# A change to a kernel

A Trainium2 kernel in Tile for eight cores. Each change is traced through the code before it is run; then its result is given, and at the end why.

## The inputs

From the reference program:

~~~python
kernel_name = 'mk_adaln_d1_jaxref_r8_ba7110'
~~~

The reference program's inputs, by name, type and shape, before any split over the cores:

~~~text
L0_attn_x: bfloat16 [1, 2048, 128]
L0_attn_w_qkv: bfloat16 [128, 16, 192]
L0_attn_w_out: bfloat16 [16, 64, 128]
L0_ffn_Wr: bfloat16 [8, 128]
L0_ffn_br: bfloat16 [8]
L0_ffn_W1: bfloat16 [8, 512, 128]
L0_ffn_b1: bfloat16 [8, 512]
L0_ffn_W2: bfloat16 [8, 128, 512]
L0_ffn_b2: bfloat16 [8, 128]
L0_c: bfloat16 [1, 128]
L0_wmod: bfloat16 [128, 768]
~~~

## The kernel

This version passes the check below. Lines that stand in the diff are not repeated here, as marked.

~~~python
# ... lines 1 to 4 stand in the diff
F32 = mybir.dt.float32
BF = mybir.dt.bfloat16
ALU = mybir.AluOpType
ACT = mybir.ActivationFunctionType
AX = mybir.AxisListType
ET = mybir.EngineType
# ... lines 11 to 21 stand in the diff
        "L0_ffn_W2": (SHARD8, None, None),
    }
def kernel(tc, ins, outs):
    nc = tc.nc
    x = ins["L0_attn_x"]
    wqkv = ins["L0_attn_w_qkv"]
    wout = ins["L0_attn_w_out"]
    Wr, br = ins["L0_ffn_Wr"], ins["L0_ffn_br"]
    W1, b1, W2, b2 = ins["L0_ffn_W1"], ins["L0_ffn_b1"], ins["L0_ffn_W2"], ins["L0_ffn_b2"]
    c_in, wmod = ins["L0_c"], ins["L0_wmod"]
    out = outs[0]
    NP = len(PIECES)
    with (
        tc.sbuf_pool(name="const", bufs=1) as cp,
        tc.sbuf_pool(name="work", bufs=2) as wp,
        tc.sbuf_pool(name="probs", bufs=4) as pp,
        tc.psum_pool(name="psS", bufs=2) as psS,
        tc.psum_pool(name="psO", bufs=1) as psO,
        tc.psum_pool(name="psM", bufs=2) as psM,
# ... lines 41 to 255 stand in the diff
            kd = q0 // 128
            segs = [(kd + i, i, n - 128 * i) for i in range(n // 128)] + [(j, 0, n) for j in range(kd)]
# ... lines 258 to 268 stand in the diff
        for ci, (q0, n) in enumerate(QCHUNKS):
            us = chunk_units(q0, n)
            for ui, (u, used) in enumerate(us):
                steps.append((ci, u, used, ui == 0, ui == len(us) - 1))
        S, P, ACC = {}, {}, {}
        def qk(i):
            ci, u, used, _, _ = steps[i]
            s = psS.tile([128, 2, 512], F32, name="s", tag="S")
            for (j, so, t0, w) in u:
                for h in range(2):
                    hs = slice(h * 64, h * 64 + 64)
                    q0 = QCHUNKS[ci][0] + t0 * 128
                    nc.tensor.matmul(s[:, h, so:so + w], lhsT=kT[hs, j * 128:(j + 1) * 128],
                                     rhs=qT[hs, q0:q0 + w], start=True, stop=True)
            S[i] = s
        def ex(i):
            ci, u, used, _, _ = steps[i]
            p = pp.tile([128, 2, 512], BF, name="p", tag="p")
            nc.scalar.activation(p[:, :, 0:used], S[i][:, :, 0:used], ACT.Exp, scale=0.125)
            for (j, so, t0, w) in u:
                if j >= QCHUNKS[ci][0] // 128:
                    nc.gpsimd.affine_select(out=p[:, :, so:so + 128], in_=p[:, :, so:so + 128],
                                            compare_op=ALU.is_ge, fill=0.0, base=0,
                                            pattern=[[0, 2], [1, 128]], channel_multiplier=-1)
            P[i] = p
        def pv(i):
            ci, u, used, fst, lst = steps[i]
            nt = QCHUNKS[ci][1] // 128
            if fst:
                ACC[ci] = [psO.tile([128, 4, 65], F32, name=f"acc{h}", tag=f"acc{h}") for h in range(2)]
            acc = ACC[ci]
            mms = [(j, so + (t - t0) * 128, t, h) for (j, so, t0, w) in u for t in range(t0, nt) for h in range(2)]
            for k, (j, o, t, h) in enumerate(mms):
                nc.tensor.matmul(acc[h][:, t, :], lhsT=P[i][:, h, o:o + 128], rhs=v[:, j, h, :],
                                 start=fst and k < 2, stop=lst and k >= len(mms) - 2, skip_group_check=True)
        def normalise(ci):
            q0, n = QCHUNKS[ci]
# ... lines 306 to 315 stand in the diff
            nt = n // 128
            pst = psM.tile([128, 4, 128], BF, name="psto", tag="m")
            for t in range(nt):
# ... lines 319 to 340 stand in the diff
            mv = wp.tile([128, 2], F32, name="mv2", tag="mv2")
            rs = wp.tile([128, 1], F32, name="rs2", tag="rs2")
            nc.vector.bn_stats(st[0:m, :], x2[0:m, :])
            nc.vector.bn_aggr(mv[0:m, :], st[0:m, :])
            if tail:
                nc.scalar.activation(rs[0:m, :], mv[0:m, 1:2], ACT.Ln, bias=epsc[0:m, :])
# ... lines 347 to 393 stand in the diff
            nc.vector.scalar_tensor_tensor(out=sc[0:m, :], in0=lg[0:m, :], scalar=mx[0:m, 0:1], in1=desc8[0:m, :],
                                           op0=ALU.is_ge, op1=ALU.mult)
# ... lines 396 to 480 stand in the diff
~~~

## The check

Each version is built for the chip and then run in the instruction-level simulator with its race detector on. The run must end, and the outputs must be finite and agree with the reference within bounds. A version can fail by a data race, a semaphore race, a deadlock, NaN or inf, wrong values, a read of memory that it has not written, or a refusal by the build. The simulator fills memory that was never written with NaN and refuses most reads of bytes that still belong to an earlier tile. Tile gives a tile its slot at its first write; tiles of one tag take their slots in the order in which the code first writes them, while other ready work may be reordered; a deadlock over slots is found when the kernel is built.

## Change 1, to the kernel above

~~~diff
--- before.py
+++ after.py
@@ -1,4 +1,3 @@
-from collections import deque
 import concourse.bass as bass
 import concourse.tile as tile
 from concourse import mybir
@@ -11,11 +10,10 @@
 GROUPS = [list(range(8))]
 SHARD8 = ("core_a", "core_b", "hbm")
 T = 2048
-CH = 512
-NCH = T // CH
 EPS = 1e-5
-QCHUNKS = [(0, 512), (512, 512), (1024, 512), (1536, 512)]
-PIECES = [(0, 1024), (1024, 1024)]
+QCHUNKS = [(0, 512), (512, 512), (1024, 512), (1536, 256), (1792, 256)]
+PIECES = [(0, 1024), (1024, 512), (1536, 512)]
+WC = 1032
 def input_shard_spec():
     return {
         "L0_ffn_W1": (SHARD8, None, None),
@@ -41,215 +39,195 @@
         tc.manual_schedule(engines={ET.PE, ET.DVE, ET.Activation, ET.Pool, ET.SP}),
     ):
         nc.scalar.preload_act_table_set("natural_log_exp_and_others")
-        wall = cp.tile([128, 8, 1024], BF, name="wall")
+        hall = cp.tile([128, 8, 192], BF, name="hall")
+        wall = cp.tile([128, 8, WC], BF, name="wall")
         orecv = [cp.tile([128, 8, n // 8], BF, name=f"orecv{i}") for i, (_, n) in enumerate(PIECES)]
         yrecv = [cp.tile([n // 8, 8, 128], BF, name=f"yrecv{i}") for i, (_, n) in enumerate(PIECES)]
-        xs = [cp.tile([128, 4, 128], BF, name=f"xs{c}") for c in range(NCH)]
-        xv = x[0].rearrange("(c p t) e -> c p t e", c=NCH, p=128)
+        xs0 = cp.tile([128, 4, 128], BF, name="xs0")
+        xo1 = cp.tile([64, 128], BF, name="xo1")
+        xo2 = cp.tile([128, 128], BF, name="xo2")
         cT = cp.tile([128, 1], BF, name="cT")
         wm = cp.tile([128, 768], BF, name="wm")
         wqn = cp.tile([128, 2, 3, 64], BF, name="wqn")
-        nc.sync.dma_start(out=xs[0][:], in_=xv[0])
+        nc.sync.dma_start(out=xs0[:], in_=x[0, 0:512, :].rearrange("(p t) e -> p t e", t=4))
         nc.scalar.dma_start(out=cT[:], in_=c_in.rearrange("o p -> p o"))
-        nc.sync.dma_start(out=wm[:], in_=wmod[:, :])
         pid_act = nc.scalar.partition_id()
         nc.scalar.dma_start(out=wqn[:].rearrange("e h s d -> e h (s d)"), in_=wqkv[:, bass.ds(pid_act * 2, 2), :])
-        for c in range(1, NCH):
-            nc.sync.dma_start(out=xs[c][:], in_=xv[c])
+        pid_sp = nc.sync.partition_id()
+        nc.sync.dma_start(out=xo2[:], in_=x[0, bass.ds(pid_sp * 128 + 1024, 128), :])
+        nc.sync.dma_start(out=xo1[:], in_=x[0, bass.ds(pid_sp * 64 + 512, 64), :])
+        nc.sync.dma_start(out=wm[:], in_=wmod[:, :])
         w1n = cp.tile([128, 4, 128], BF, name="w1n")
         nc.sync.dma_start(out=w1n[:], in_=W1[0].rearrange("(c p) d -> p c d", p=128))
         w2n = cp.tile([128, 512], BF, name="w2n")
         nc.sync.dma_start(out=w2n[:], in_=W2[0])
+        b1o = cp.tile([128, 4], BF, name="b1o")
+        b2o = cp.tile([128, 1], BF, name="b2o")
+        with nc.allow_non_contiguous_dma(reason="one small bias vector, loaded once"):
+            nc.sync.dma_start(out=b1o[:], in_=b1[bass.ds(pid_sp, 1), :].rearrange("o (c p) -> p (o c)", p=128))
+            nc.sync.dma_start(out=b2o[:], in_=b2[bass.ds(pid_sp, 1), :].rearrange("o p -> p o"))
         wo = cp.tile([128, 8, 128], BF, name="wo")
         nc.sync.dma_start(out=wo[:], in_=wout.rearrange("(r h) d e -> (h d) r e", h=2))
-        b1n = cp.tile([32, 128], BF, name="b1n")
-        nc.sync.dma_start(out=b1n[:], in_=b1.rearrange("e (c p) -> (e c) p", p=128))
+        b1z = cp.tile([128, 128], BF, name="b1z")
+        nc.sync.dma_start(out=b1z[0:32, :], in_=b1.rearrange("e (c p) -> (e c) p", p=128))
         wrn = cp.tile([8, 128], BF, name="wrn")
         nc.sync.dma_start(out=wrn[:], in_=Wr[:, :])
         brn = cp.tile([1, 8], BF, name="brn")
         nc.sync.dma_start(out=brn[:], in_=br[:].unsqueeze(0))
-        b2n = cp.tile([1, 8, 128], BF, name="b2n")
-        nc.sync.dma_start(out=b2n[:], in_=b2[:, :].unsqueeze(0))
-        pid_sp = nc.sync.partition_id()
+        b2n = cp.tile([8, 128], BF, name="b2n")
+        nc.sync.dma_start(out=b2n[:], in_=b2[:, :])
         xown = []
         for i, (t0, n) in enumerate(PIECES):
             t = cp.tile([n // 8, 128], BF, name=f"xown{i}")
             nc.sync.dma_start(out=t[:], in_=x[0, bass.ds(pid_sp * (n // 8) + t0, n // 8), :])
             xown.append(t)
+        zer = cp.tile([128, 512], BF, name="zer")
+        nc.vector.memset(zer[:], 0.0)
         epsc = cp.tile([128, 1], F32, name="epsc")
         nc.vector.memset(epsc[:], EPS)
-        mhalf = cp.tile([128, 4], F32, name="mhalf")
+        mhalf = cp.tile([128, 1], F32, name="mhalf")
         nc.vector.memset(mhalf[:], -0.5)
+        onesf = cp.tile([128, 128], F32, name="onesf")
+        nc.vector.memset(onesf[:], 1.0)
+        v = cp.tile([128, 16, 2, 65], BF, name="v")
+        nc.vector.memset(v[:, :, :, 64:65], 1.0)
         identf = cp.tile([128, 128], F32, name="identf")
-        nc.gpsimd.memset(identf[:], 1.0)
-        nc.gpsimd.affine_select(out=identf[:], in_=identf[:], compare_op=ALU.is_equal, fill=0.0,
+        nc.gpsimd.affine_select(out=identf[:], in_=onesf[:], compare_op=ALU.is_equal, fill=0.0,
                                 base=0, pattern=[[1, 128]], channel_multiplier=-1)
         ident = cp.tile([128, 128], BF, name="ident")
         nc.gpsimd.tensor_copy(ident[:], identf[:])
-        v = cp.tile([128, 16, 2, 65], BF, name="v")
-        nc.gpsimd.memset(v[:, :, :, 64:65], 1.0)
-        onesf = cp.tile([128, 128], F32, name="onesf")
-        nc.gpsimd.memset(onesf[:], 1.0)
-        onerow = cp.tile([128, 128], BF, name="onerow")
-        nc.gpsimd.memset(onerow[:], 0.0)
-        nc.gpsimd.memset(onerow[0:1, :], 1.0)
-        desc8 = cp.tile([128, 8], F32, name="desc8")
-        for e in range(8):
-            nc.gpsimd.memset(desc8[:, e:e + 1], float(8 - e))
-        b2g = cp.tile([128, 8, 128], BF, name="b2g")
-        nc.gpsimd.memset(b2g[:], 0.0)
         wq = cp.tile([128, 3, 2, 64], BF, name="wq")
         mod = cp.tile([128, 6], F32, name="mod")
         sc1 = cp.tile([128, 2], F32, name="sc1")
         gate = cp.tile([128, 2], F32, name="gate")
-        def modulation():
-            sg = cp.tile([128, 1], F32, name="sg")
-            nc.scalar.activation(sg[:], cT[:], ACT.Exp, scale=-1.0)
-            nc.vector.tensor_scalar_add(sg[:], sg[:], 1.0)
-            nc.vector.reciprocal(sg[:], sg[:])
-            sil = cp.tile([128, 1], F32, name="sil")
-            nc.vector.tensor_mul(sil[:], sg[:], cT[:])
-            sil2 = cp.tile([128, 2], BF, name="sil2")
-            nc.vector.tensor_copy(sil2[:, 0:1], sil[:])
-            nc.vector.tensor_sub(sil2[:, 1:2], sil[:], sil2[:, 0:1])
-            psm = psM.tile([128, 6, 2], F32, name="psmod", tag="m")
-            for j in range(6):
-                nc.tensor.matmul(psm[:, j, :], lhsT=wm[:, j * 128:(j + 1) * 128], rhs=sil2[:], start=True, stop=True)
-            yield
-            mod2 = cp.tile([128, 6, 2], F32, name="mod2")
-            nc.vector.tensor_copy(mod2[:], psm[:])
-            nc.vector.tensor_add(mod[:], mod2[:, :, 0], mod2[:, :, 1])
-            nc.vector.tensor_scalar_add(sc1[:], mod[:, 1::3], 1.0)
-            yield
+        sg = cp.tile([128, 1], F32, name="sg")
+        sil = cp.tile([128, 1], F32, name="sil")
+        sil2 = cp.tile([128, 2], BF, name="sil2")
+        def warm(k, cols=512):
+            w = psS.tile([128, 2, 512], F32, name="warm", tag="S")
+            for j in range(k):
+                nc.tensor.matmul(w[:, j % 2, 0:cols], lhsT=zer[:, 0:128], rhs=zer[:, 0:cols], start=True, stop=True)
+        def gates():
             gmag = cp.tile([128, 2], F32, name="gmag")
             gsgn = cp.tile([128, 2], F32, name="gsgn")
             nc.vector.scalar_tensor_tensor(out=gmag[:], in0=mod[:, 2::3], scalar=-1.0, in1=mod[:, 2::3],
                                            op0=ALU.mult, op1=ALU.max)
+            nc.vector.tensor_scalar(gsgn[:], mod[:, 2::3], 0.0, 2.0, op0=ALU.is_ge, op1=ALU.mult)
             nc.vector.tensor_scalar_max(gmag[:], gmag[:], 0.25)
-            nc.vector.tensor_scalar(gsgn[:], mod[:, 2::3], 0.0, 2.0, op0=ALU.is_ge, op1=ALU.mult)
             nc.vector.scalar_tensor_tensor(out=gate[:], in0=gsgn[:], scalar=-1.0, in1=gmag[:],
                                            op0=ALU.add, op1=ALU.mult)
         qT = cp.tile([128, T], BF, name="qT")
         kT = cp.tile([128, T], BF, name="kT")
-        ln = {}
-        def ln_stats(c, on_act):
-            st = wp.tile([128, 4, 6], F32, name="st", tag="st")
-            mv = wp.tile([128, 4, 2], F32, name="mv", tag="mv")
-            rs = wp.tile([128, 4], F32, name="rs", tag="rs")
-            for t in range(4):
-                nc.vector.bn_stats(st[:, t, :], xs[c][:, t, :])
-            for t in range(4):
-                nc.vector.bn_aggr(mv[:, t, :], st[:, t, :])
-            if on_act:
-                nc.scalar.activation(rs[:], mv[:, :, 1], ACT.Ln, bias=epsc[:])
-                nc.scalar.activation(rs[:], rs[:], ACT.Exp, scale=-0.5)
-            else:
-                vr = wp.tile([128, 4], F32, name="vr", tag="vr")
-                nc.vector.tensor_scalar_add(vr[:], mv[:, :, 1], EPS)
-                nc.gpsimd.tensor_tensor(out=rs[:], in0=vr[:], in1=mhalf[:], op=ALU.pow)
-            ln[c] = (mv, rs)
+        h0 = cp.tile([128, 512], BF, name="h0")
+        hown = cp.tile([128, 192], BF, name="hown")
+        def hsrc(c):
+            if c == 0:
+                return h0[:], [h0[:, t * 128:(t + 1) * 128] for t in range(4)]
+            if c == 1:
+                return hall[:, :, 0:64], [hall[:, 2 * t:2 * t + 2, 0:64] for t in range(4)]
+            r0 = 4 * (c - 2)
+            return hall[:, r0:r0 + 4, 64:192], [hall[:, r0 + t, 64:192] for t in range(4)]
         def evac(eng, o, i):
             if eng == "a":
                 nc.scalar.copy(o, i)
             else:
                 nc.vector.tensor_copy(o, i)
-        def qkv(c, early, engs="vvvv"):
-            mv, rs = ln[c]
-            xn = wp.tile([128, 4, 128], BF, name="xn", tag="xn")
-            if early:
-                nm = wp.tile([128, 4], F32, name="nm", tag="nm")
-                nc.vector.scalar_tensor_tensor(out=nm[:], in0=mv[:, :, 0], scalar=-1.0, in1=rs[:], op0=ALU.mult, op1=ALU.mult)
-            for t in range(4):
-                if early and t >= 2:
-                    nc.scalar.activation(xn[:, t, :], xs[c][:, t, :], ACT.Identity, bias=nm[:, t:t + 1], scale=rs[:, t:t + 1])
-                else:
-                    nc.vector.tensor_scalar(xn[:, t, :], xs[c][:, t, :], mv[:, t, 0:1], rs[:, t:t + 1],
-                                            op0=ALU.subtract, op1=ALU.mult)
-            yield
-            pst = psM.tile([128, 4, 128], BF, name="pst", tag="m")
-            for t in range(4):
-                nc.tensor.transpose(pst[:, t, :], xn[:, t, :], ident[:])
-            yield
-            hT = wp.tile([128, 512], BF, name="hT", tag="hT")
-            ho = hT[:].rearrange("e (p t) -> e t p", t=4)
-            if engs[0] == "a":
-                nc.scalar.activation(ho, pst[:], ACT.Identity, bias=mod[:, 0:1], scale=sc1[:, 0:1])
-            else:
-                nc.vector.tensor_scalar(ho, pst[:], sc1[:, 0:1], mod[:, 0:1], op0=ALU.mult, op1=ALU.add)
-            yield
-            cs = slice(c * CH, (c + 1) * CH)
-            for w, dst in ((1, kT), (0, qT)):
-                ps = psM.tile([128, 512], F32, name="psqk", tag="m")
-                nc.tensor.matmul(ps[:], lhsT=wq[:, w, :, :].rearrange("e h d -> e (h d)"), rhs=hT[:], start=True, stop=True)
-                evac(engs[1 + w], dst[:, cs], ps[:])
-                yield
+        def kq_mm(c, w):
+            ps = psM.tile([128, 512], F32, name="psqk", tag="m")
+            nc.tensor.matmul(ps[:], lhsT=wq[:, w, :, :].rearrange("e h d -> e (h d)"), rhs=hsrc(c)[0], start=True, stop=True)
+            return ps
+        def v_mm(c):
             psv = psM.tile([128, 4, 2, 64], F32, name="psv", tag="m")
             for t in range(4):
-                nc.tensor.matmul(psv[:, t, :, :].rearrange("p h d -> p (h d)"), lhsT=hT[:, t * 128:(t + 1) * 128],
+                nc.tensor.matmul(psv[:, t, :, :].rearrange("p h d -> p (h d)"), lhsT=hsrc(c)[1][t],
                                  rhs=wq[:, 2, :, :].rearrange("e h d -> e (h d)"), start=True, stop=True)
-            yield
-            evac(engs[3], v[:, c * 4:(c + 1) * 4, :, 0:64], psv[:])
-        def ln_qkv(c):
-            ln_stats(c, False)
-            yield
-            yield
-            yield from qkv(c, False)
-        wown = cp.tile([128, 1024], BF, name="wown")
+            return psv
+        def kqv(c, engs="vvv"):
+            cs = slice(c * 512, (c + 1) * 512)
+            ps = kq_mm(c, 1)
+            yield
+            evac(engs[0], kT[:, cs], ps[:])
+            ps = kq_mm(c, 0)
+            yield
+            evac(engs[1], qT[:, cs], ps[:])
+            ps = v_mm(c)
+            yield
+            evac(engs[2], v[:, c * 4:(c + 1) * 4, :, 0:64], ps[:])
+        wown = cp.tile([128, WC], BF, name="wown")
         w2g = cp.tile([128, 512], BF, name="w2g")
-        b1T = cp.tile([128, 32], F32, name="b1T")
+        nb1T = cp.tile([128, 32], F32, name="nb1T")
         wrT = cp.tile([128, 8], F32, name="wrT")
         wog = cp.tile([128, 8, 128], BF, name="wog")
         brB = cp.tile([128, 8], F32, name="brB")
-        gB = [cp.tile([128, 128], F32, name=f"gB{g}") for g in range(2)]
+        gB = cp.tile([128, 2, 128], F32, name="gB")
+        b2z = cp.tile([128, 128], BF, name="b2z")
+        cz = cp.tile([128, 128], BF, name="cz")
+        desc8 = cp.tile([128, 8], F32, name="desc8")
+        def late_constants():
+            nc.gpsimd.memset(b1z[32:64, :], 0.0)
+            nc.gpsimd.memset(b1z[64:128, :], 0.0)
+            nc.gpsimd.memset(b2z[:], 0.0)
+            nc.gpsimd.memset(cz[:], 0.0)
+            nc.gpsimd.memset(wown[:, 1024:WC], 0.0)
+            for e in range(8):
+                nc.gpsimd.memset(desc8[:, e:e + 1], float(8 - e))
         def weights(cc):
-            nc.gpsimd.tensor_scalar_mul(w2g[:], w2n[:], gate[:, 1:2])
+            nc.vector.tensor_scalar_mul(w2g[:], w2n[:], gate[:, 1:2])
             psw = psM.tile([128, 4, 128], BF, name="psw1", tag="m")
             for k in range(4):
                 nc.tensor.transpose(psw[:, k, :], w1n[:, k, :], ident[:])
             yield
             nc.vector.tensor_copy(wown[:, 0:512], psw[:].rearrange("p a b -> p (a b)"))
-            yield
             psw = psM.tile([128, 4, 128], BF, name="psw2", tag="m")
             for k in range(4):
                 nc.tensor.transpose(psw[:, k, :], w2g[:, k * 128:(k + 1) * 128], ident[:])
             yield
             nc.vector.tensor_copy(wown[:, 512:1024], psw[:].rearrange("p a b -> p (a b)"))
             yield
+            psc = psM.tile([128, 1], F32, name="psc", tag="m")
+            for k in range(4):
+                nc.tensor.matmul(psc[:], lhsT=wown[:, 512 + k * 128:512 + (k + 1) * 128], rhs=b1o[:, k:k + 1],
+                                 start=(k == 0), stop=(k == 3))
+            yield
+            nc.vector.scalar_tensor_tensor(out=wown[:, 1024:1025], in0=b2o[:], scalar=gate[:, 1:2], in1=psc[:],
+                                           op0=ALU.mult, op1=ALU.add)
+            yield
             inc = cc.remote_dma_broadcast_einops(wall[:], wown[:], remote_sem=cc.sems[0], repeat="R p f -> S p R f")
             cc.wait_inc(cc.sems[0], inc, acquire=[wall[:]])
-            yield
         def tables():
             dgs = []
             for g in range(2):
                 dg = wp.tile([128, 128], F32, name="dg", tag="dg")
-                nc.vector.tensor_scalar_mul(dg[:], identf[:], gate[:, g:g + 1])
+                nc.gpsimd.tensor_scalar_mul(dg[:], identf[:], gate[:, g:g + 1])
                 dgs.append(dg)
             yield
+            yield
+            psg = psM.tile([128, 2, 128], F32, name="psg", tag="m")
             for g in range(2):
-                psg = psM.tile([128, 128], F32, name="psg", tag="m")
-                nc.tensor.matmul(psg[:], lhsT=onesf[:], rhs=dgs[g][:], start=True, stop=True)
-                yield
-                nc.vector.tensor_copy(gB[g][:], psg[:])
-                yield
-            nc.gpsimd.tensor_tensor(out=wog[:], in0=wo[:], in1=gB[0][:].unsqueeze(1).to_broadcast([128, 8, 128]),
+                nc.tensor.matmul(psg[:, g, :], lhsT=onesf[:], rhs=dgs[g][:], start=True, stop=True)
+            yield
+            nc.vector.tensor_copy(gB[:], psg[:])
+            psb = psM.tile([128, 64], BF, name="psb", tag="m")
+            nc.tensor.transpose(psb[:, 0:32], b1z[0:32, :], ident[0:32, 0:32])
+            nc.tensor.transpose(psb[:, 32:40], wrn[:], ident[0:8, 0:8])
+            yield
+            nc.gpsimd.tensor_tensor(out=b2z[0:8, :], in0=b2n[:], in1=gB[0:8, 1, :], op=ALU.mult)
+            nc.gpsimd.tensor_tensor(out=wog[:], in0=wo[:], in1=gB[:, 0, :].unsqueeze(1).to_broadcast([128, 8, 128]),
                                     op=ALU.mult)
-            psb = psM.tile([128, 64], BF, name="psb", tag="m")
-            nc.tensor.transpose(psb[:, 0:32], b1n[:], ident[0:32, 0:32])
-            yield
-            nc.vector.tensor_copy(b1T[:], psb[:, 0:32])
-            psb = psM.tile([128, 64], BF, name="psb2", tag="m")
-            nc.tensor.transpose(psb[:, 0:8], wrn[:], ident[0:8, 0:8])
-            yield
-            nc.vector.tensor_copy(wrT[:], psb[:, 0:8])
+            nc.vector.tensor_scalar_mul(nb1T[:], psb[:, 0:32], -1.0)
+            nc.vector.tensor_copy(wrT[:], psb[:, 32:40])
             brf = cp.tile([1, 8], F32, name="brf")
             nc.vector.tensor_copy(brf[:], brn[:])
-            nc.vector.tensor_tensor(out=b2g[0:1, :, :], in0=b2n[:],
-                                    in1=gB[1][0:1, :].unsqueeze(1).to_broadcast([1, 8, 128]), op=ALU.mult)
             yield
             psr = psM.tile([128, 8], F32, name="psbr", tag="m")
             nc.tensor.matmul(psr[:], lhsT=onesf[0:1, :], rhs=brf[:], start=True, stop=True)
             yield
             nc.vector.tensor_copy(brB[:], psr[:])
+        def constants_T():
+            pst = psM.tile([8, 128], BF, name="pscz", tag="m")
+            nc.tensor.transpose(pst[:], wall[:, :, 1024], ident[:])
+            yield
+            nc.vector.tensor_copy(cz[0:8, :], pst[:])
         rinv = cp.tile([128, 16, 2], F32, name="rinv")
         oT = cp.tile([128, T], BF, name="oT")
         def chunk_units(q0, n):
@@ -258,11 +236,11 @@
             units = []
             while segs:
                 u, used = [], 0
-                for sg in list(segs):
-                    if used + sg[2] <= 512:
-                        u.append((sg[0], used, sg[1], sg[2]))
-                        used += sg[2]
-                        segs.remove(sg)
+                for sg_ in list(segs):
+                    if used + sg_[2] <= 512:
+                        u.append((sg_[0], used, sg_[1], sg_[2]))
+                        used += sg_[2]
+                        segs.remove(sg_)
                 units.append((u, used))
             return units
         steps = []
@@ -306,10 +284,10 @@
             nt, k0 = n // 128, q0 // 128
             on = wp.tile([128, 4, 2, 64], BF, name="on", tag="on")
             for h in range(2):
-                ri = rinv[:, k0:k0 + nt, h]
-                nc.vector.reciprocal(ri, ACC[ci][h][:, 0:nt, 64])
+                nc.vector.reciprocal(rinv[:, k0:k0 + nt, h], ACC[ci][h][:, 0:nt, 64])
+            for h in range(2):
                 nc.vector.tensor_tensor(out=on[:, 0:nt, h, :], in0=ACC[ci][h][:, 0:nt, 0:64],
-                                        in1=ri.unsqueeze(2).to_broadcast([128, nt, 64]), op=ALU.mult)
+                                        in1=rinv[:, k0:k0 + nt, h].unsqueeze(2).to_broadcast([128, nt, 64]), op=ALU.mult)
             return on
         def out_T(ci, on):
             q0, n = QCHUNKS[ci]
@@ -319,22 +297,26 @@
                 nc.tensor.transpose(pst[:, t, :], on[:, t, :, :].rearrange("p h d -> p (h d)"), ident[:])
             yield
             nc.vector.tensor_copy(oT[:, q0:q0 + n], pst[:, 0:nt, :].rearrange("p t q -> p (t q)"))
-            yield
-        def piece(cc, i, tail):
+        def a2a(cc, i):
             t0, n = PIECES[i]
-            m = n // 8
             inc = cc.remote_dma_broadcast_einops(
                 orecv[i][:], oT[:, t0:t0 + n].rearrange("p (s f) -> p s f", s=8),
                 remote_sem=cc.sems[1 + 2 * i], rearrange="R p S f -> S p R f")
             cc.wait_inc(cc.sems[1 + 2 * i], inc, acquire=[orecv[i][:]])
-            yield
-            yield
-            psx = psM.tile([128, 128], F32, name="psx", tag="m")
-            for r in range(8):
+        def result(cc, i, y):
+            m = PIECES[i][1] // 8
+            inc = cc.remote_dma_broadcast_einops(yrecv[i][:], y[0:m, :], remote_sem=cc.sems[2 + 2 * i],
+                                                 repeat="R p e -> S p R e")
+            cc.wait_inc(cc.sems[2 + 2 * i], inc, acquire=[yrecv[i][:]])
+        def store(i):
+            t0, n = PIECES[i]
+            return nc.sync.dma_start(out=out[0, t0:t0 + n, :].rearrange("(r p) e -> p r e", r=8), in_=yrecv[i][:])
+        def outproj(i, psx, rs_):
+            m = PIECES[i][1] // 8
+            for r in rs_:
                 nc.tensor.matmul(psx[0:m, :], lhsT=orecv[i][:, r, :], rhs=wog[:, r, :], start=(r == 0), stop=(r == 7))
-                if r == 3:
-                    yield
-            yield
+        def ln2_stats(i, psx, tail):
+            m = PIECES[i][1] // 8
             x2 = wp.tile([128, 128], F32, name="x2", tag="x2")
             nc.vector.tensor_add(x2[0:m, :], psx[0:m, :], xown[i][:])
             st = wp.tile([128, 6], F32, name="st2", tag="st2")
@@ -347,47 +329,16 @@
                 nc.scalar.activation(rs[0:m, :], rs[0:m, :], ACT.Exp, scale=-0.5)
             else:
                 vr = wp.tile([128, 1], F32, name="vr2", tag="vr2")
-                nc.vector.tensor_scalar_add(vr[0:m, :], mv[0:m, 1:2], EPS)
+                nc.gpsimd.tensor_scalar_add(vr[0:m, :], mv[0:m, 1:2], EPS)
                 nc.gpsimd.tensor_tensor(out=rs[0:m, :], in0=vr[0:m, :], in1=mhalf[0:m, 0:1], op=ALU.pow)
-            yield
+            return x2, mv, rs
+        def ln2_norm(m, x2, mv, rs):
             xn = wp.tile([128, 128], F32, name="xn2", tag="xn2")
             nc.vector.tensor_scalar(xn[0:m, :], x2[0:m, :], mv[0:m, 0:1], rs[0:m, 0:1], op0=ALU.subtract, op1=ALU.mult)
-            yield
-            pst = psM.tile([128, 128], F32, name="pst2", tag="m")
-            nc.tensor.transpose(pst[:, 0:m], xn[0:m, :], identf[0:m, 0:m])
-            yield
-            h2 = wp.tile([128, 128], BF, name="h2", tag="h2")
-            nc.vector.tensor_scalar(h2[:, 0:m], pst[:, 0:m], sc1[:, 1:2], mod[:, 3:4], op0=ALU.mult, op1=ALU.add)
-            h2f = wp.tile([128, 128], F32, name="h2f", tag="h2f")
-            nc.vector.tensor_scalar(h2f[:, 0:m], pst[:, 0:m], sc1[:, 1:2], mod[:, 3:4], op0=ALU.mult, op1=ALU.add)
-            yield
-            def zmm(e):
-                if tail:
-                    zt = psS.tile([128, 2, 512], F32, name="ztail", tag="S")[:, 0, :].rearrange("p (k t) -> p k t", k=4)
-                else:
-                    zt = psM.tile([128, 4, 128], F32, name="psz", tag="m")
-                for k in range(4):
-                    nc.tensor.matmul(zt[:, k, 0:m], lhsT=wall[:, e, k * 128:(k + 1) * 128], rhs=h2[:, 0:m],
-                                     start=True, stop=True)
-                return zt
-            def relu(e, zt):
-                hz = wp.tile([128, 4, 128], BF, name="hz", tag="hz")
-                for k in range(4):
-                    bb = b1T[:, e * 4 + k:e * 4 + k + 1]
-                    if tail and k >= 2:
-                        nc.scalar.activation(hz[:, k, 0:m], zt[:, k, 0:m], ACT.Relu, bias=bb)
-                    else:
-                        nc.vector.tensor_scalar(hz[:, k, 0:m], zt[:, k, 0:m], bb, 0.0, op0=ALU.add, op1=ALU.max)
-                return hz
-            psl = psM.tile([128, 8], F32, name="psl", tag="m")
-            nc.tensor.matmul(psl[0:m, :], lhsT=h2f[:, 0:m], rhs=wrT[:], start=True, stop=True)
-            zt = zmm(0)
-            yield
+            return xn
+        def route(m, psl):
             lg = wp.tile([128, 8], F32, name="lg", tag="lg")
             nc.vector.tensor_add(lg[0:m, :], psl[0:m, :], brB[0:m, :])
-            hz = relu(0, zt)
-            zt = zmm(1)
-            yield
             mx = wp.tile([128, 2], F32, name="mx", tag="mx")
             nc.vector.reduce_max(mx[0:m, 0:1], lg[0:m, :], axis=AX.X)
             sc = wp.tile([128, 8], F32, name="sc", tag="sc")
@@ -396,85 +347,248 @@
             nc.vector.reduce_max(mx[0:m, 1:2], sc[0:m, :], axis=AX.X)
             oh = wp.tile([128, 8], F32, name="oh", tag="oh")
             nc.vector.tensor_scalar(oh[0:m, :], sc[0:m, :], mx[0:m, 1:2], None, op0=ALU.is_equal)
+            return oh
+        def piece(cc, i):
+            m = PIECES[i][1] // 8
+            G = 128 // m
+            a2a(cc, i)
+            yield
+            yield
+            psx = psM.tile([128, 128], F32, name="psx", tag="m")
+            outproj(i, psx, range(8))
+            yield
+            x2, mv, rs = ln2_stats(i, psx, False)
+            yield
+            yield
+            xn = ln2_norm(m, x2, mv, rs)
+            yield
+            pst = psM.tile([128, 128], F32, name="pst2", tag="m")
+            nc.tensor.transpose(pst[:, 0:m], xn[0:m, :], identf[0:m, 0:m])
+            yield
+            h2f = wp.tile([128, 128], F32, name="h2f", tag="h2f")
+            nc.vector.tensor_scalar(h2f[:, 0:m], pst[:, 0:m], sc1[:, 1:2], mod[:, 3:4], op0=ALU.mult, op1=ALU.add)
+            h2 = wp.tile([128, 128], BF, name="h2", tag="h2")
+            nc.gpsimd.tensor_copy(h2[:, 0:m], h2f[:, 0:m])
+            yield
+            def zmm(g):
+                zt = psM.tile([128, G * 4, m], F32, name="psz", tag="m")
+                for j in range(G * 4):
+                    e, k = g * G + j // 4, j % 4
+                    nc.tensor.matmul(zt[:, j, :], lhsT=wall[:, e, k * 128:(k + 1) * 128], rhs=h2[:, 0:m],
+                                     start=True, stop=True)
+                return zt
+            psl = psM.tile([128, 8], F32, name="psl", tag="m")
+            nc.tensor.matmul(psl[0:m, :], lhsT=h2f[:, 0:m], rhs=wrT[:], start=True, stop=True)
+            z = zmm(0)
+            yield
+            oh = route(m, psl)
             prev = x2
-            for e in range(8):
-                if e < 7:
-                    hzn = relu(e + 1, zt)
-                    yield
-                psy = psM.tile([128, 128], F32, name="psy", tag="m")
-                for k in range(4):
-                    nc.tensor.matmul(psy[0:m, :], lhsT=hz[:, k, 0:m], rhs=wall[:, e, 512 + k * 128:512 + (k + 1) * 128],
-                                     start=(k == 0), stop=False)
-                nc.tensor.matmul(psy[0:m, :], lhsT=onerow[:, 0:m], rhs=b2g[:, e, :], start=False, stop=True)
-                if e < 6:
-                    zt = zmm(e + 2)
-                ya = wp.tile([128, 128], F32 if e < 7 else BF, name="ya", tag="ya" if e < 7 else "yo")
+            NG = 8 // G
+            hz, y = {}, {}
+            for g in range(NG + 2):
+                if g >= 2:
+                    for j in range(G):
+                        e = (g - 2) * G + j
+                        ya = wp.tile([128, 128], F32 if e < 7 else BF, name="ya", tag="ya" if e < 7 else "yo")
+                        nc.vector.scalar_tensor_tensor(out=ya[0:m, :], in0=y[g - 2][0:m, j, :], scalar=oh[0:m, e:e + 1],
+                                                       in1=prev[0:m, :], op0=ALU.mult, op1=ALU.add)
+                        prev = ya
+                if g < NG:
+                    hz[g] = wp.tile([128, G * 4, m], BF, name="hz", tag="hz")
+                    nc.vector.tensor_tensor(out=hz[g][:], in0=z[:], in1=nb1T[:, g * G * 4:(g + 1) * G * 4].unsqueeze(2)
+                                            .to_broadcast([128, G * 4, m]), op=ALU.max)
+                if g + 1 < NG:
+                    z = zmm(g + 1)
+                if 1 <= g <= NG:
+                    y[g - 1] = psM.tile([128, G, 128], F32, name="psy", tag="m")
+                    for j in range(G):
+                        e = (g - 1) * G + j
+                        for k in range(4):
+                            nc.tensor.matmul(y[g - 1][0:m, j, :], lhsT=hz[g - 1][:, j * 4 + k, :],
+                                             rhs=wall[:, e, 512 + k * 128:512 + (k + 1) * 128],
+                                             start=(k == 0), stop=False)
+                        nc.tensor.matmul(y[g - 1][0:m, j, :], lhsT=ident[:, e:e + 1].to_broadcast([128, m]), rhs=cz[:],
+                                         start=False, stop=True)
                 yield
-                nc.vector.scalar_tensor_tensor(out=ya[0:m, :], in0=psy[0:m, :], scalar=oh[0:m, e:e + 1], in1=prev[0:m, :],
-                                               op0=ALU.mult, op1=ALU.add)
-                prev = ya
-                hz = hzn
-            inc = cc.remote_dma_broadcast_einops(yrecv[i][:], prev[0:m, :], remote_sem=cc.sems[2 + 2 * i],
-                                                 repeat="R p e -> S p R e")
-            cc.wait_inc(cc.sems[2 + 2 * i], inc, acquire=[yrecv[i][:]])
-            nc.sync.dma_start(out=out[0, t0:t0 + n, :].rearrange("(r p) e -> p r e", r=8), in_=yrecv[i][:])
+            result(cc, i, prev)
+        def last_piece(cc, i):
+            m = PIECES[i][1] // 8
+            G = 512 // (4 * m)
+            a2a(cc, i)
+            warm(6, 256)
+            psx = psO.tile([128, 128], F32, name="psxl", tag="acc0")
+            outproj(i, psx, range(8))
+            st_prev = store(i - 1)
+            x2, mv, rs = ln2_stats(i, psx, True)
+            warm(6, 256)
+            xn = ln2_norm(m, x2, mv, rs)
+            pst = psO.tile([128, 128], F32, name="pst2l", tag="acc1")
+            nc.tensor.transpose(pst[:, 0:m], xn[0:m, :], identf[0:m, 0:m])
+            h2 = wp.tile([128, 128], BF, name="h2", tag="h2")
+            nc.vector.tensor_scalar(h2[:, 0:m], pst[:, 0:m], sc1[:, 1:2], mod[:, 3:4], op0=ALU.mult, op1=ALU.add)
+            h2f = wp.tile([128, 128], F32, name="h2f", tag="h2f")
+            nc.scalar.activation(h2f[:, 0:m], pst[:, 0:m], ACT.Identity, bias=mod[:, 3:4], scale=sc1[:, 1:2])
+            zs = [psS.tile([128, 2, 512 // m, m], F32, name="zl", tag="S") for _ in range(2)]
+            def zmm(g):
+                for j in range(G * 4):
+                    e, k = g * G + j // 4, j % 4
+                    o = zs[g // 2][:, g % 2, j, :]
+                    nc.tensor.matmul(o, lhsT=wall[:, e, k * 128:(k + 1) * 128], rhs=h2[:, 0:m], start=True, stop=False)
+                    nc.tensor.matmul(o, lhsT=b1z[:], rhs=ident[:, e * 4 + k:e * 4 + k + 1].to_broadcast([128, m]),
+                                     start=False, stop=True)
+            NG = 8 // G
+            assert NG == 4
+            zmm(0)
+            psl = psO.tile([128, 8], F32, name="psll", tag="acc0")
+            nc.tensor.matmul(psl[0:m, :], lhsT=h2f[:, 0:m], rhs=wrT[:], start=True, stop=True)
+            hz = []
+            for g in range(NG):
+                hz.append(cp.tile([128, 512 // m, m], BF, name=f"hzl{g}"))
+                if g < 3:
+                    nc.scalar.activation(hz[g][:], zs[g // 2][:, g % 2, :, :], ACT.Relu)
+                if g == 0:
+                    zmm(1)
+                    zmm(2)
+                    zmm(3)
+            oh = route(m, psl)
+            nc.vector.tensor_scalar_max(hz[3][:], zs[1][:, 1, :, :], 0.0)
+            y = [psM.tile([128, 4, 128], F32, name="psyl", tag="m") for _ in range(2)]
+            prev = x2
+            order = [0, 3, 1, 2]
+            for gi, g in enumerate(order):
+                for j in range(G):
+                    e = g * G + j
+                    o = y[gi // 2][0:m, (gi % 2) * G + j, :]
+                    for k in range(4):
+                        nc.tensor.matmul(o, lhsT=hz[g][:, j * 4 + k, :], rhs=wall[:, e, 512 + k * 128:512 + (k + 1) * 128],
+                                         start=(k == 0), stop=False)
+                    nc.tensor.matmul(o, lhsT=ident[:, e:e + 1].to_broadcast([128, m]), rhs=b2z[:], start=False, stop=True)
+                for j in range(G):
+                    e = g * G + j
+                    fin = gi == 3 and j == G - 1
+                    ya = wp.tile([128, 128], BF if fin else F32, name="ya", tag="yo" if fin else "ya")
+                    nc.vector.scalar_tensor_tensor(out=ya[0:m, :], in0=y[gi // 2][0:m, (gi % 2) * G + j, :],
+                                                   scalar=oh[0:m, e:e + 1], in1=prev[0:m, :], op0=ALU.mult, op1=ALU.add)
+                    prev = ya
+            result(cc, i, prev)
+            store(i)
         def run(g):
             for _ in g:
                 pass
         with tc.collective(replica_groups=GROUPS,
-                           shared_outs=[wall[:]] + [t[:] for t in orecv] + [t[:] for t in yrecv],
-                           sems=1 + 2 * NP) as cc:
-            mg = modulation()
-            ln_stats(0, True)
-            next(mg)
-            g0 = qkv(0, True, "vava")
-            next(g0)
-            nc.vector.tensor_copy(wq[:].rearrange("e s h d -> e h s d"), wqn[:])
-            next(g0)
-            next(mg)
-            run(g0)
-            ln_stats(1, True)
-            g1 = qkv(1, True, "avav")
-            side = [g1, mg]
-            g2, g3 = ln_qkv(2), ln_qkv(3)
-            queue = deque([g2, tables(), weights(cc), g3])
-            WIDTH = 2
-            ready = {1: g1, 2: g2, 3: g3}
-            def advance():
-                while len(side) < WIDTH and queue:
-                    side.append(queue.popleft())
-                for g in list(side):
-                    try:
-                        next(g)
-                    except StopIteration:
+                           shared_outs=[hall[:], wall[:]] + [t[:] for t in orecv] + [t[:] for t in yrecv],
+                           sems=2 + 2 * NP) as cc:
+            hsem = cc.sems[1 + 2 * NP]
+            warm(8)
+            nc.scalar.activation(sg[:], cT[:], ACT.Exp, scale=-1.0)
+            st = cp.tile([128, 6, 6], F32, name="st")
+            mv = cp.tile([128, 6, 2], F32, name="mv")
+            rs = cp.tile([128, 6], F32, name="rs")
+            nc.vector.memset(mv[:, 5, :], 1.0)
+            tiles = [(xs0[:, t, :], t, 128) for t in range(4)] + [(xo2[:], 4, 128), (xo1[:], 5, 64)]
+            for (xt, t, np_) in tiles[:4]:
+                nc.vector.bn_stats(st[0:np_, t, :], xt)
+            for (xt, t, np_) in tiles[:4]:
+                nc.vector.bn_aggr(mv[0:np_, t, :], st[0:np_, t, :])
+            nc.scalar.activation(rs[:, 0:4], mv[:, 0:4, 1], ACT.Ln, bias=epsc[:])
+            nc.scalar.activation(rs[:, 0:4], rs[:, 0:4], ACT.Exp, scale=-0.5)
+            nc.gpsimd.tensor_scalar_add(sg[:], sg[:], 1.0)
+            nc.gpsimd.tensor_tensor(out=sil[:], in0=cT[:], in1=sg[:], op=ALU.divide)
+            nc.gpsimd.tensor_copy(sil2[:, 0:1], sil[:])
+            nc.gpsimd.tensor_tensor(out=sil2[:, 1:2], in0=sil[:], in1=sil2[:, 0:1], op=ALU.subtract)
+            for (xt, t, np_) in tiles[4:]:
+                nc.vector.bn_stats(st[0:np_, t, :], xt)
+            for (xt, t, np_) in tiles[4:]:
+                nc.vector.bn_aggr(mv[0:np_, t, :], st[0:np_, t, :])
+            nc.scalar.activation(rs[:, 4:6], mv[:, 4:6, 1], ACT.Ln, bias=epsc[:])
+            nc.scalar.activation(rs[:, 4:6], rs[:, 4:6], ACT.Exp, scale=-0.5)
+            psm = psM.tile([128, 6, 2], F32, name="psmod", tag="m")
+            for j in range(6):
+                nc.tensor.matmul(psm[:, j, :], lhsT=wm[:, j * 128:(j + 1) * 128], rhs=sil2[:], start=True, stop=True)
+            xn = cp.tile([128, 6, 128], BF, name="xn")
+            def norm(t):
+                xt, _, np_ = tiles[t]
+                nc.vector.tensor_scalar(xn[0:np_, t, :], xt, mv[0:np_, t, 0:1], rs[0:np_, t:t + 1],
+                                        op0=ALU.subtract, op1=ALU.mult)
+            for t in range(4):
+                norm(t)
+            pst = psM.tile([128, 128, 4], BF, name="pst", tag="m")
+            for t in range(4):
+                nc.tensor.transpose(pst[:, :, t], xn[:, t, :], ident[:])
+            mod2 = cp.tile([128, 6, 2], F32, name="mod2")
+            nc.vector.tensor_copy(mod2[:], psm[:])
+            nc.vector.tensor_add(mod[:], mod2[:, :, 0], mod2[:, :, 1])
+            nc.vector.tensor_scalar_add(sc1[:], mod[:, 1::3], 1.0)
+            norm(4)
+            nc.vector.tensor_scalar(h0[:], pst[:].rearrange("e p t -> e (p t)"), sc1[:, 0:1], mod[:, 0:1],
+                                    op0=ALU.mult, op1=ALU.add)
+            norm(5)
+            pso = psM.tile([128, 192], BF, name="pso", tag="m")
+            nc.tensor.transpose(pso[:, 64:192], xn[:, 4, :], ident[:])
+            nc.tensor.transpose(pso[:, 0:64], xn[0:64, 5, :], ident[0:64, 0:64])
+            nc.gpsimd.tensor_copy(wq[:].rearrange("e s h d -> e h s d"), wqn[:])
+            nc.vector.tensor_scalar(hown[:], pso[:], sc1[:, 0:1], mod[:, 0:1], op0=ALU.mult, op1=ALU.add)
+            psk = kq_mm(0, 1)
+            psq = kq_mm(0, 0)
+            nc.vector.tensor_copy(kT[:, 0:512], psk[:])
+            nc.scalar.copy(qT[:, 0:512], psq[:])
+            inc = cc.remote_dma_broadcast_einops(hall[:], hown[:], remote_sem=hsem, repeat="R p f -> S p R f")
+            cc.wait_inc(hsem, inc, acquire=[hall[:]])
+            qk(0)
+            psv = v_mm(0)
+            nc.vector.tensor_copy(v[:, 0:4, :, 0:64], psv[:])
+            gates()
+            late_constants()
+            g1 = kqv(1)
+            N = len(steps)
+            first = {ci: min(i for i in range(N) if steps[i][0] == ci) for ci in range(len(QCHUNKS))}
+            G2, G3 = kqv(2), kqv(3)
+            plan = [(first[1], weights(cc)), (first[1] + 1, tables()), (first[1] + 2, G2),
+                    (first[2] + 2, constants_T()), (first[2] + 4, G3)]
+            need = {1: g1, 2: G2, 3: G3, 4: G3}
+            finished = set()
+            side = [g1]
+            def step(g):
+                try:
+                    next(g)
+                    return True
+                except StopIteration:
+                    finished.add(id(g))
+                    if g in side:
                         side.remove(g)
-            N = len(steps)
-            done_tokens = 0
-            pi = 0
-            qk(0)
+                    return False
+            def after(i, g):
+                plan.append((i, g))
             for i in range(N):
                 ex(i)
                 if i + 1 < N:
                     if steps[i + 1][3]:
-                        need = QCHUNKS[steps[i + 1][0]][0] // CH
-                        gen = ready.get(need)
-                        while gen in side or gen in queue:
-                            advance()
+                        g = need[steps[i + 1][0]]
+                        while id(g) not in finished:
+                            step(g)
                     qk(i + 1)
                 if i >= 1:
                     pv(i - 1)
                     if steps[i - 1][4]:
                         ci = steps[i - 1][0]
                         on = normalise(ci)
-                        queue.appendleft(out_T(ci, on))
-                        done_tokens += QCHUNKS[ci][1]
-                        if pi < NP and sum(PIECES[pi]) == done_tokens:
-                            queue.insert(1, piece(cc, pi, False))
-                            pi += 1
-                advance()
+                        after(i + 1, out_T(ci, on))
+                        done = QCHUNKS[ci][0] + QCHUNKS[ci][1]
+                        for pi in range(NP - 1):
+                            if sum(PIECES[pi]) == done:
+                                after(i + 3, piece(cc, pi))
+                for (i0, g) in [p for p in plan if p[0] <= i]:
+                    side.append(g)
+                plan = [p for p in plan if p[0] > i]
+                for g in list(side):
+                    step(g)
             pv(N - 1)
             on = normalise(steps[N - 1][0])
-            queue.append(out_T(steps[N - 1][0], on))
-            while side or queue:
-                advance()
-            run(piece(cc, NP - 1, True))
+            for (_, g) in plan:
+                side.append(g)
+            side.append(out_T(steps[N - 1][0], on))
+            store(0)
+            while side:
+                for g in list(side):
+                    step(g)
+            last_piece(cc, NP - 1)
~~~

### Trace

1. Hunks in order.
- Header: five QCHUNKS, three PIECES (1024, 512, 512), `WC = 1032`.
- Loads: `hall`, `xs0`, `xo1`, `xo2`, `b1o`, `b2o`, `b1z`, `b2n`; constants move between Pool and DVE.
- Modulation and chunk helpers: `h0`, `hown`, `hsrc`, `kqv`. Chunks 1 to 3 now arrive by broadcast.
- `weights`, `tables`, `constants_T`: column 1024 of `wown`, plus `cz`, `b2z`, `nb1T`.
- `normalise`, `out_T`, `a2a`, `result`, `store`, `piece`, `last_piece`: tags "m", "S", "acc0", "acc1", "hz", "ya".
- Driver: semaphores, `plan`, `need`, and the 36-step loop.

2. Token layout. `xs0` uses `(p t)`, so row p, slot t is token 4p+t. `pst[:, :, t]` puts it at column 4p+t, and `h0` reads that flat. `hown` holds 64 columns from `pid*64+512`, then 128 from `pid*128+1024`. `hall[:, r, 0:64]` is therefore tokens 512+64r. For c=3, `r0 = 4` gives 1536 onward. Each `hsrc` covers 512 columns, in token order.

3. Does `nc.tensor.transpose(pst[:, :, t], xn[:, t, :], ident[:])` land where it is named? The output is 2-byte with a step of four elements (8 bytes). The Trainium skill's PSUM page says that on silicon a 2-byte transpose stores pairs into one 4-byte word, so a stepped output goes astray. On that account p=1 of t=0 would fall beside p=0, and odd p slots would stay unwritten. Taken as a plain access pattern, the four writes fill all 512 elements exactly once. The printed lines do not show whether the check's simulator carries the pairing. This remains open and is the largest risk. The other bf16 transposes (`pso`, `psb`, `pscz`, `psw`, `psto`) are unit-step with even counts.

4. Semaphores. NP=3, so `sems=2 + 2 * NP` gives 8. Weights use 0, `a2a` uses 1, 3, 5, `result` uses 2, 4, 6, and `hsem` is index 7. Each is incremented by one broadcast and waited on once with its own `acquire`. None is shared.

5. Partial statistics. `bn_aggr` for `xo1` fills only `mv[0:64, 5]`, yet ACT reads `mv[:, 4:6, 1]` on all 128 partitions. `nc.vector.memset(mv[:, 5, :], 1.0)` fills the rest beforehand. `norm(5)` and its transpose use 64 rows. Nothing unwritten is read.

6. Steps per chunk: 3, 7, 11, 7, 8, so N=36 and the firsts are 0, 3, 10, 21, 28. In chunk 3 the first unit holds 256+128=384 columns, and `ex` reads `0:used`. In `pv`, `k < 2` starts acc0 and acc1 once each; later columns find cleared bits in the bank and overwrite.

7. Producers before readers.
- `g1` is drained at i=2 by the `need` loop.
- G2 starts at 5 and finishes at 8, before chunk 2's `qk` at i=9. G3 runs 14 to 17, before i=20.
- `weights` runs i=3 to 8 and issues the `wall` broadcast at 8. `constants_T` reads `wall[:, :, 1024]` at 12, after the acquire.
- `late_constants` clears `wown[:, 1024:WC]` before column 1024 is written.
- `id(g)` in `finished` could be confused by a reused id, but `need` keeps g1, G2 and G3 alive throughout.

8. Pieces. `out_T(1)` runs at 11 and 12; piece 0 starts at 13, so oT is written before `a2a`. Piece 0's g=0 is at 22, g=9 at 31, and the result at 32. `store(0)` follows the loop. Piece 1 starts at 24 after `out_T(2)` at 22 and 23, and ends in the `while side` loop. `last_piece` then issues `store(1)`; its own `a2a` follows `out_T(4)`.

9. Can tag "m" (two slots) deadlock with three generators? At i=6 the tiles are K's `psqk` (from i=5), `psc`, `psg`, then Q's `psqk`. `psg` waits for the kT evacuation, the next DVE instruction, which needs only the older `psqk`. Q waits for the `psc` read at i=7, again first on DVE. At i=26, `psx` waits for the `ya` read at i=27, which does not need `psx`. `y4` then waits for the `x2` add, which needs `psx` alone. At i=22, `psto` takes the slot freed by `hz` and is copied at 23. No cycle appears.

10. Values of the bias trick. max(z, -b)+b = relu(z+b). `psc` is gated W2 times b1, and column 1024 adds gated b2. `cz[0:8]` then has one row per expert, selected by `ident[:, e:e+1]`. The last piece instead adds `b1z` inside z and uses `b2z`. Zero rows of `b1z`, `b2z` and `cz` come from Pool memsets, so no NaN meets a zero weight.

11. Accumulation in shared banks. `last_piece` issues each z pair and each five-matmul y group consecutively. A later `start=True` clears bits but keeps data, so finished sums survive. DVE reads of y and PE writes to the same bank are ordered by the framework's bank tracking. PSUM totals 4+2+2 = 8 banks; `zl` is 4096 bytes, matching an S slot.

12. Operands. Pool touches no PSUM: `dg`, `sil` and `b2z` are all SBUF. Each DVE tensor op has at most one PSUM input. `hz` for m=128 and m=64 are both 512 elements. `x2`, `oh` and the F32 `ya` tiles of piece 0 are finished with by i=31, and two buffers cover piece 1. The three-dimensional `lhsT` from `hall` has 128 columns; the Trainium skill does not say it is refused.

13. Weighing. Ordering, slots, semaphores and arithmetic all close. The riskiest new access by schedule is the read of `hall`, closed by `cc.wait_inc(hsem, inc, acquire=[hall[:]])`. The strided bf16 transpose in step 3 is a silicon hazard, and it would be met first, as unwritten or misplaced values, if the simulator models the pairing. No printed line shows that it does. The forecast is a pass, with that reservation.

Verdict before the run: it passes the check (chance of passing: 64 in 100).

### Result

The version was refused by the build.

~~~text
AssertionError: tensor_tensor on nc.gpsimd: divide with in0 dt.bfloat16, in1 dt.float32 and out dt.float32 has no Pool-engine datapath: with a floating-point out the Pool engine runs only pow, or add, subtract and mult on floating-point inputs (neuron-cc: NCC_IBIR766 "the Pool engine only supports pow/add/subtract/mult for float TensorTensor", or NCC_IXCG966 / NCC_IXCG083 when in0 is a 32- or 64-bit integer); use nc.vector.tensor_tensor
~~~

## Trying a fix

The message, printed whole, says that the Pool engine has no datapath for a divide with in0 bfloat16, in1 float32 and out float32. The line is `nc.gpsimd.tensor_tensor(out=sil[:], in0=cT[:], in1=sg[:], op=ALU.divide)`: `cT` is BF, `sg` and `sil` are F32. The change set it off by folding the old VectorE reciprocal and multiply into one Pool divide. A repair has to supply cT/(1+exp(-cT)) without a Pool divide. The kernel before the change did this on VectorE with `reciprocal` and `tensor_mul` over the same operands, so that pair is known to build; the neighbouring Pool add, copy and subtract can stay. The other printed Pool `tensor_tensor` calls use subtract, mult or pow on floating-point inputs, which the message allows.

~~~diff
--- before.py
+++ after.py
@@ -494,5 +494,6 @@
             nc.scalar.activation(rs[:, 0:4], rs[:, 0:4], ACT.Exp, scale=-0.5)
             nc.gpsimd.tensor_scalar_add(sg[:], sg[:], 1.0)
-            nc.gpsimd.tensor_tensor(out=sil[:], in0=cT[:], in1=sg[:], op=ALU.divide)
+            nc.vector.reciprocal(sg[:], sg[:])
+            nc.vector.tensor_mul(sil[:], sg[:], cT[:])
             nc.gpsimd.tensor_copy(sil2[:, 0:1], sil[:])
             nc.gpsimd.tensor_tensor(out=sil2[:, 1:2], in0=sil[:], in1=sil2[:, 0:1], op=ALU.subtract)
~~~

No divide is left on Pool, and both new instructions stood in the passing kernel. On VectorE they follow the first four `bn_aggr` calls and wait for the Pool add, which waits only for the Exp; Pool's copy then waits for `sil`. No cycle and no new tile arise. The refusal may have hidden a second fault: the bf16 transposes into `pst[:, :, t]` have a stepped PSUM output, and that risk weighs most. Chance of passing: 54 in 100.

The patched version was refused by the build.

~~~text
AssertionError: matmul: the stationary operand (lhsT) lowers to [[1536, 128], [192, 2], [1, 64]], which must be a [K, M] pattern with exactly one free dimension (got 3 dims including the partition dim); slice or rearrange lhsT so its free dims merge (the compiler back end: "RHS AP can only have one free dimension")
~~~

### A second try, on top of the first

The first try's cause held: the divide refusal is gone, and a fault it hid now shows. The stationary operand is `hall[:, 2 * t:2 * t + 2, 0:64]`, which `hsrc(1)` hands to `v_mm`. `hall` has 8*192 = 1536 elements a row, so two blocks step by 192 with 64 elements each; these cannot merge, giving two free dimensions where one is allowed. The other printed `lhsT` operands have one. One repair is to supply contiguous 128-column slices. One copy into `h1` keeps the broadcast and token order, and it waits for the count acquired on `hall`. Step 3's stepped bf16 `pst` is a separate fault: per the Trainium skill's PSUM page, transposes store pairs in words. Packed blocks, reordered by the `h0` write as before the change, mend it.

~~~diff
--- before.py
+++ after.py
@@ -120,4 +120,5 @@
         kT = cp.tile([128, T], BF, name="kT")
         h0 = cp.tile([128, 512], BF, name="h0")
+        h1 = cp.tile([128, 512], BF, name="h1")
         hown = cp.tile([128, 192], BF, name="hown")
         def hsrc(c):
@@ -125,5 +126,5 @@
                 return h0[:], [h0[:, t * 128:(t + 1) * 128] for t in range(4)]
             if c == 1:
-                return hall[:, :, 0:64], [hall[:, 2 * t:2 * t + 2, 0:64] for t in range(4)]
+                return h1[:], [h1[:, t * 128:(t + 1) * 128] for t in range(4)]
             r0 = 4 * (c - 2)
             return hall[:, r0:r0 + 4, 64:192], [hall[:, r0 + t, 64:192] for t in range(4)]
@@ -145,4 +146,6 @@
         def kqv(c, engs="vvv"):
             cs = slice(c * 512, (c + 1) * 512)
+            if c == 1:
+                nc.vector.tensor_copy(h1[:].rearrange("e (r f) -> e r f", r=8), hall[:, :, 0:64])
             ps = kq_mm(c, 1)
             yield
@@ -514,7 +517,7 @@
             for t in range(4):
                 norm(t)
-            pst = psM.tile([128, 128, 4], BF, name="pst", tag="m")
+            pst = psM.tile([128, 4, 128], BF, name="pst", tag="m")
             for t in range(4):
-                nc.tensor.transpose(pst[:, :, t], xn[:, t, :], ident[:])
+                nc.tensor.transpose(pst[:, t, :], xn[:, t, :], ident[:])
             mod2 = cp.tile([128, 6, 2], F32, name="mod2")
             nc.vector.tensor_copy(mod2[:], psm[:])
@@ -522,5 +525,5 @@
             nc.vector.tensor_scalar_add(sc1[:], mod[:, 1::3], 1.0)
             norm(4)
-            nc.vector.tensor_scalar(h0[:], pst[:].rearrange("e p t -> e (p t)"), sc1[:, 0:1], mod[:, 0:1],
+            nc.vector.tensor_scalar(h0[:].rearrange("e (p t) -> e t p", t=4), pst[:], sc1[:, 0:1], mod[:, 0:1],
                                     op0=ALU.mult, op1=ALU.add)
             norm(5)
~~~

Each `h1` slice has one free dimension, and blocks 2t and 2t+1 stay adjacent, so token order holds. `h1` takes 1024 bytes per partition. Its copy holds VectorE until the `hall` broadcast lands, but `hown` is written and sent before it, so no cycle arises. The `pst` tile keeps its size and `h0` keeps column 4p+t. What remains is a further refusal or value fault in the later pieces, which no run has yet reached. Chance of passing: 66 in 100.

The patched version passed the check.

The passing run confirms the `h1` copy and the VectorE reciprocal pair for the check; the patched version was not run on a chip. The patch cures both refusals. It gives up the direct read of `hall` for chunk 1, spends 1024 bytes a partition, and holds VectorE for the broadcast. Splitting the `v_mm` matmuls of chunk 1 into 64-column halves was another place, and was not tried. The `pst` hunks were not tested alone, so no run shows that they were needed; their ground is the pairing on silicon that step 3 describes.

## Why change 1 failed

Two build rules decide the case, both read from the messages. With a floating-point output, Pool's `tensor_tensor` runs only pow, or add, subtract and mult on floating-point inputs. Outside the DoubleRow modes, a matmul's stationary operand must lower to one partition dimension and exactly one free dimension. Before the change, `nc.vector.reciprocal` and `nc.vector.tensor_mul` kept the division off Pool, and `hT[:, t * 128:(t + 1) * 128]` gave every V matmul a contiguous slice.

On a chip. The build refuses this version, so no program exists and nothing reaches a chip.

The trace in hindsight. Step 12 passed over both faults. Its words "Pool touches no PSUM: `dg`, `sil` and `b2z` are all SBUF" are true, but they check the memory of the operands and never the operation. The line carries `op=ALU.divide` on `nc.gpsimd`, while the block that it replaced ran `nc.vector.reciprocal` and a multiply. It also counted 128 columns in the `lhsT` sliced from `hall` and let it pass; the second build refused it. The count of columns was right, but the number of free dimensions was what mattered.

Step 3 suspected the stepped bf16 transpose `pst[:, :, t]`. The second refusal came at a later matmul in the code, and the patched version had removed the stepped output, so no run tested its effect.

Step 13's forecast of a pass was wrong. It ranked schedule and silicon hazards and gave no weight to whether the builder accepts each instruction. Step 4's 8 semaphores and step 6's 36 steps recount correctly, and the patched version passes with both unchanged.

To carry over. When a change moves arithmetic to the Pool engine, check the operation and dtypes as well as the memory: per the message, `tensor_tensor` there with a floating-point output has pow, add, subtract and mult, and no divide. When it changes where a stationary operand is read from, check that the free dimensions of the slice merge into one; the right number of columns is not enough.
